# A change to a kernel

A Trainium2 kernel in raw Bass. Each change is traced through the code before it is run; then its result is given, and at the end why.

## The inputs

From the reference program:

~~~python
kernel_name = 'mk_prb_d1_jaxref_r4_476f96'
~~~

The reference program's inputs, by name, type and shape:

~~~text
L0_attn_u: float32 [1, 2048, 512]
L0_attn_in_proj_w: float32 [2320, 512]
L0_attn_conv_w: float32 [1280, 4]
L0_attn_conv_b: float32 [1280]
L0_attn_dt_bias: float32 [16]
L0_attn_A_log: float32 [16]
L0_attn_D_skip: float32 [16]
L0_attn_norm_w: float32 [1024]
L0_attn_out_proj_w: float32 [512, 1024]
L0_ffn_w_gate_router: float32 [8, 512]
L0_ffn_w_gate_proj: float32 [8, 192, 512]
L0_ffn_w_up_proj: float32 [8, 192, 512]
L0_ffn_w_down_proj: float32 [8, 512, 192]
~~~

## The kernel

This version passes the check below. Parts that the changes do not touch are left out, as marked.

~~~python
from contextlib import ExitStack
import concourse.bass as bass
from concourse import mybir
ALU = mybir.AluOpType
ACT = mybir.ActivationFunctionType
AX = mybir.AxisListType
F32 = mybir.dt.float32
F32R = mybir.dt.float32r
BF16 = mybir.dt.bfloat16
U32 = mybir.dt.uint32
I32 = mybir.dt.int32
SIZES = {F32: 4, F32R: 4, BF16: 2, U32: 4, I32: 4}
P = 128
TOKENS, D = 2048, 512
KD = D // P
INNER, STATE, HEADS, HD, TAPS = 1024, 128, 16, 64, 4
XB = INNER // P
CB = XB + 2
E, F = 8, 192
FH = F // 2
T = TOKENS // P
G = T // 2
GT = 2 * P
C = HEADS + E
HALO = TAPS - 1
# ... lines 26 to 39 left out
SLOT = 2 * GU + 2 * DW
PAIRS = ((True, 0), (True, 1), (True, 2), (False, 0), (True, 3), (True, 4), (False, 1), (False, 2), (False, 3))
# ... lines 42 to 48 stand in the diff
        self.nc, self.at, self.end = nc, start, end
    def __call__(self, name, shape, dt=F32):
# ... lines 51 to 67 left out
        eng.wait_ge(semaphore, n)
def static(i, *values):
# ... lines 70 to 77 stand in the diff
        def sem(name):
            return ctx.enter_context(nc.semaphore(name))
# ... lines 80 to 82 left out
        cs_d = dram("cs_d", (T, HEADS, P))
# ... lines 84 to 87 left out
        tri = sb("tri", [P, P])
        cs_tok = sb("cs_tok", [P, RING, HEADS])
        dt_tok = sb("dt_tok", [P, RING, HEADS])
        landed = Area(nc, sb.at, top)("landed", [1, J], I32)
        conv_w, conv_b = sb("conv_w", [P, CB, TAPS]), sb("conv_b", [P, CB])
        d_skip, norm_w = sb("d_skip", [P, XB]), sb("norm_w", [P, XB])
        ones, nhalf = sb("ones", [P, 1]), sb("nhalf", [P, 2])
# ... lines 95 to 98 left out
        bias_bc = sb("bias_bc", [P, HEADS])
        a_bc = sb("a_bc", [P, HEADS])
        sel = sb("sel", [2 * C, C])
# ... lines 102 to 117 left out
        w_as_read = Area(nc, slots_at, top)("w_as_read", [P, NP, 2, KD, 2 * P])
        whl = sb("whl", [P, NP, 2, KD, 2 * P], F32R)
        raw_at = sb.at
        raw = sb("raw", [P, CB, HALO + GT])
        xs = [sb("xs0", [P, CB, GT])]
# ... lines 123 to 131 left out
        wo = sb("wo", [P, XB, D])
        carry = sb("carry", [P, XB, 2, HD])
        e2 = sb("e2", [P, XB, P])
        tx = [sb(f"tx{i}", [P, 2, GT]) for i in range(2)]
# ... lines 136 to 147 left out
        wr_raw = Area(nc, xdd_at, top)("wr_raw", [P, KD, C])
# ... lines 149 to 192 left out
        rows_sb = rt[0:2 * HEADS, 0:P]
        x_in = [sem(f"x_in{i}") for i in range(2)]
        wr_in, ident_in_s, c_in, dt_in, tri_in_s = sem("wr_in"), sem("ident_in"), sem("c_in"), sem("dt_in"), sem("tri_in")
        sel_in_s, row_in_s, wo_in = sem("sel_in"), sem("row_in"), sem("wo_in")
        w_raw = [sem(f"w_raw{n}") for n in range(NP)]
        pad_out, tab_in_s = sem("pad_out"), sem("tab_in")
        zero_done, nh_done = sem("zero_done"), sem("nh_done")
        prep = sem("prep")
# ... lines 201 to 205 left out
        r_done, rt_done, j_done, lg_done = sem("r_done"), sem("rt_done"), sem("j_done"), sem("lg_done")
        soft, neg_done, ex_done, dt_done, da_done = sem("soft"), sem("neg_done"), sem("ex_done"), sem("dt_done"), sem("da_done")
# ... lines 208 to 214 stand in the diff
        e2_in, res_in = sem("e2_in"), sem("res_in")
        btr, btok_done, xtr, xdt_done = sem("btr"), sem("btok_done"), sem("xtr"), sem("xdt_done")
        dsub, dec_done, seg, me = sem("dsub"), sem("dec_done"), sem("seg"), sem("me")
        e2_done, cbt, cbm_done, m_done, xdd_done = sem("e2_done"), sem("cbt"), sem("cbm_done"), sem("m_done"), sem("xdd_done")
# ... lines 219 to 241 left out
        def columns(n):
            convolved, i = PAIRS[n]
# ... lines 244 to 263 left out
        def sync(sp):
            def load_x(q):
                need(sp, in_full, NP * (q - 1))
                sp.dma_start(x_of(q)[:, :, :], x_g[q]).then_inc(x_in[q % 2], 16)
            def load_w(n):
                sp.dma_start(w_as_read[:, n, 1, :, :], w_in[:, :, columns(n)]).then_inc(w_raw[n], 16)
            def store_xn(q):
                sp.wait_ge(xn_done, 2 * q + 2)
                sp.dma_start(xn_g[q], x_of(q)[:, :, :]).then_inc(xn_out[q % 2], 16)
            def store_rows(q):
                sp.wait_ge(rows_copied, q + 1)
                sp.dma_start(cs_rows[q], rows_sb).then_inc(cs_out, 16)
            def load_decays(t):
                sp.wait_ge(cs_out, 16 * (t // 2 + 1))
                need(sp, ydiag, 2 * (t - 1))
                sp.dma_start(m[t % 2][:, :, :], cs_d[t].unsqueeze(0).broadcast_to([P, HEADS, P])).then_inc(bc_in[t % 2], 16)
            def load_decays2(t):
                need(sp, yadd, t)
                for half in range(2):
                    sp.dma_start(e2[half * HD:(half + 1) * HD, :, :],
                                 cs_d[t][half * XB:(half + 1) * XB, :].unsqueeze(0).broadcast_to([HD, XB, P])
                                 ).then_inc(e2_in, 16)
            def load_res(t):
                need(sp, o_done, t)
                sp.dma_start(res[:, :], x_t[t]).then_inc(res_in, 16)
            def store(t):
# ... lines 290 to 314 stand in the diff
            store_rows(0)
# ... lines 316 to 321 stand in the diff
                    load_x(g + 2)
                if t + 1 < T:
# ... lines 324 to 326 left out
                if c == 0 and g + 2 < G:
                    store_xn(g + 2)
                if c == 0 and g + 1 < G:
# ... lines 330 to 333 left out
                if t == T - 3:
                    sp.wait_ge(in_full, NP * (G - 1))
                    sp.dma_start(tabc[:, :], tab_in.broadcast_to([P, TAB_N])).then_inc(tab_in_s, 16)
            sp.wait_ge(ydiag, 2 * T)
            load_expert(sp, 5)
            sp.wait_ge(ss, T)
            load_expert(sp, 6)
            load_expert(sp, 7)
            store(T - 1)
            sp.wait_ge(o_out, 16 * T)
            def may(j, par, r):
                if static(j, 1, 2):
                    sp.wait_ge(y_out[1 - par], 16)
                else:
                    sp.wait_ge(y_out[1 - par], sp.value_load(landed[0:1, bass.ds(j, 1)], min_val=16, max_val=8 * J + 16))
                sp.sem_inc(may_add, 1)
            sp.wait_ge(eidx_done, 3)
            for j in range(1, J):
                may(j, j % 2, j // 2)
        def load_expert(eng, e):
# ... lines 354 to 373 stand in the diff
                pool.dma_start(out[at:at + P, :], o[:, :]).then_inc(pad_out, 16)
            def sums(t):
# ... lines 376 to 385 left out
            for t in range(T):
# ... lines 387 to 402 left out
                pool.tensor_tensor(carry[:, :, :, :], carry[:, :, :, :], heads(cd, c), ALU.mult).then_inc(cdec, 1)
# ... lines 404 to 409 left out
                pool.wait_ge(inz_free, NZ * (g + 1))
# ... lines 411 to 429 left out
            pool.wait_ge(in_full, NP * G)
            for i in range(2):
                pool.wait_ge(xn_out[i], 16 * (G // 2))
# ... lines 433 to 444 left out
        def expert_high(act, e):
            act.wait_ge(ew_in[e], 32)
            act.copy(gu_hi(e), gu_lo(e).bitcast(F32)).then_inc(ew_hi, 1)
            act.copy(d_hi(e), d_lo(e).bitcast(F32)).then_inc(ew_hi, 1)
        def expert_low(dve, e):
            dve.wait_ge(ew_hi, 2 * e + 1)
            dve.tensor_tensor(gu_lo(e), gu_lo(e).bitcast(F32), gu_hi(e).bitcast(F32), ALU.subtract
                              ).then_inc(gu_lo_done, 1)
            dve.wait_ge(ew_hi, 2 * e + 2)
            dve.tensor_tensor(d_lo(e), d_lo(e).bitcast(F32), d_hi(e).bitcast(F32), ALU.subtract).then_inc(d_lo_done, 1)
        def turned_half(q, half):
            return (py if q == 1 else pxb)[half][:, :, :].rearrange("p (k a) l -> p k (a l)", k=2)
        def router_out(q):
            if q < 2:
                return po[0:2 * C, 0:GT], po[:, GT:GT + 2 * C]
            bank = pxb[0][:, :, :].rearrange("p b l -> p (b l)")
            return bank[0:2 * C, 0:GT], bank[:, GT:GT + 2 * C]
        def of_ring(ring, q):
            at = 2 * q % RING
# ... lines 464 to 471 stand in the diff
                    act.copy(xh[q % 2][:, 2 * half:2 * half + 2, :], turned_half(q, half)).then_inc(xh_done, 1)
# ... lines 473 to 479 stand in the diff
                act.wait_ge(j_done, q + 1)
                act.copy(lg[:, 2 * q:2 * q + 2, :].rearrange("p t c -> p (t c)"), router_out(q)[1]).then_inc(lg_done, 1)
            def step_exp(q):
                act.wait_ge(neg_done, q + 1)
                act.activation(ex[:, :, :], ex[:, :, :], ACT.Exp).then_inc(ex_done, 1)
# ... lines 485 to 491 stand in the diff
                        need(act, ctap, g * (3 * CB))
                        act.copy(raw[:, :, 0:HALO], raw[:, :, GT:GT + HALO]).then_inc(halo, 1)
                        act.wait_ge(halo, g + 1)
                    act.copy(raw[:, 2 * i:2 * i + 2, HALO:HALO + GT], bank[:, :, :]).then_inc(inx_free, 1)
                    act.wait_ge(inx_free, g * NX + i + 1)
                    for b in (2 * i, 2 * i + 1):
                        act.activation(xs[par][:, b, :], raw[:, b, 0:GT], ACT.Identity, bias=conv_b[:, b:b + 1],
# ... lines 499 to 510 stand in the diff
                need(act, cdec, t - 1)
                act.activation(dec[c][:, :], dec[c][:, :], ACT.Exp)
                act.activation(cd[c][:, :], m[c][:, :, P - 1], ACT.Exp).then_inc(dec_done, 1)
                act.wait_ge(dec_done, t + 1)
            def kernel_part(t, part, parts):
                c = t % 2
                for hd in range(HEADS * part // parts, HEADS * (part + 1) // parts):
                    act.activation(m[c][:, hd, :], m[c][:, hd, :], ACT.Relu, bias=cs_tok[:, t % RING, hd:hd + 1],
                                   scale=-1.0).then_inc(seg, 1)
                if part == parts - 1:
                    act.wait_ge(seg, t * HEADS + HEADS)
                    act.activation(m[c][:, :, :], m[c][:, :, :], ACT.Exp, scale=-1.0).then_inc(me, 1)
# ... lines 523 to 535 left out
            act.wait_ge(wr_in, 16)
# ... lines 537 to 575 stand in the diff
                more = t < T - 1
                prepares = g + 2 < G
                act.wait_ge(btr, t + 1)
                need(act, st, t)
                act.copy(btok[:, :], pk_b).then_inc(btok_done, 1)
                if t == T - 2:
# ... lines 582 to 587 stand in the diff
                act.activation(e2[:, :, :], e2[:, :, :], ACT.Exp).then_inc(e2_done, 1)
                if c == 1 and prepares:
                    router_rows(g + 2)
                if more:
                    decay_factors(t + 1)
                    kernel_part(t + 1, 0, 4)
                if t == T - 3:
                    act.wait_ge(b1, 1)
                    act.activation(t1[2][:, :], t1[2][:, :], ACT.Exp).then_inc(e1, 1)
# ... lines 597 to 602 left out
                for n in taken[1:2]:
                    stage(g + 1, n)
                if c == 1 and prepares:
                    scores(g + 2)
                if more:
                    kernel_part(t + 1, 1, 4)
                    kernel_part(t + 1, 2, 4)
                if c == 1 and prepares:
                    step_exp(g + 2)
                if c == 0 and prepares:
# ... lines 613 to 618 stand in the diff
                    for e in ((0, 1), (2, 3))[c]:
                        expert_high(act, e)
                for n in taken[3:]:
                    stage(g + 1, n)
            act.sem_inc(y_done, CR)
            def high(j, par):
                act.wait_ge(gtr, j + 1 + CR)
                act.copy(xgh[par][:, :, :], px[par][:, :, :]).then_inc(x_hi, 1)
            def result(j, par, r):
# ... lines 628 to 632 left out
                act.activation(yo[par][:, :], pd[par][:, :], ACT.Copy,
                               scale=prob[:, bass.ds(j, 1)]).then_inc(y_done, 1)
            def body(j, par, r):
                act.wait_ge(gu, j + 1)
                act.wait_ge(hg_done, j + CR)
                act.activation(th[:, :], pg[par][:, 0:F], ACT.Tanh, scale=0.5).then_inc(th_done, 1)
# ... lines 639 to 643 left out
                act.copy(hh[par][:, :, :], ph[par]).then_inc(h_hi, 1)
# ... lines 645 to 653 left out
        def vector(dve):
# ... lines 655 to 657 left out
            def statistics(q):
                dve.wait_ge(x_in[q % 2], 16 * (q // 2 + 1))
                need(dve, xn_done, 2 * (q - 1))
                for c in range(2):
                    dve.bn_stats(stats[q % 2][:, c, :], x_of(q)[:, c, :]).then_inc(bn_done, 1)
            def spread(q):
                st_q = stats[q % 2]
                dve.wait_ge(bn_done, 2 * q + 2)
                need(dve, rstdx_done, q)
                need(dve, xn_done, 2 * q)
                norm.step(dve.tensor_tensor(dif[:, :], st_q[:, :, 1], st_q[:, :, 4], ALU.subtract))
                norm.step(dve.scalar_tensor_tensor(out=veps[:, :], in0=st_q[:, :, 2], scalar=D * EPS, in1=st_q[:, :, 5],
                                                   op0=ALU.add, op1=ALU.add))
                norm.after()
                norm.step(dve.scalar_tensor_tensor(out=mean[:, :], in0=dif[:, :], scalar=-0.5, in1=st_q[:, :, 1],
                                                   op0=ALU.mult, op1=ALU.add))
                norm.after()
                norm.step(dve.scalar_tensor_tensor(out=dif[:, :], in0=dif[:, :], scalar=0.25, in1=dif[:, :],
                                                   op0=ALU.mult, op1=ALU.mult))
                norm.after()
                dve.scalar_tensor_tensor(out=veps[:, :], in0=veps[:, :], scalar=1.0 / D, in1=dif[:, :],
                                         op0=ALU.mult, op1=ALU.add).then_inc(veps_done, 1)
            def normalise(q):
                dve.wait_ge(rstdx_done, q + 1)
                norm.after()
                for c in range(2):
                    xx = x_of(q)[:, c, :]
                    dve.tensor_scalar(xx, xx, mean[:, c:c + 1], rstdx[:, c:c + 1], ALU.subtract, ALU.mult
                                      ).then_inc(xn_done, 1)
            def group_low(q):
                dve.wait_ge(turned, 2 * q + 2)
                if q >= 2:
                    dve.wait_ge(xn_out[q % 2], 16 * (q // 2 + 1))
                for half in range(2):
                    ks = slice(2 * half, 2 * half + 2)
                    dve.wait_ge(xh_done, 2 * q + half + 1)
# ... lines 694 to 702 stand in the diff
                    dve.wait_ge(lg_done, q + 1)
                    dve.wait_ge(dt_in, 32)
                    time.step(dve.tensor_tensor(v[:, :, :], lg[:, 2 * q:2 * q + 2, 0:HEADS],
                                                bias_bc[:, :].unsqueeze(1).broadcast_to([P, 2, HEADS]), ALU.add))
                elif n == 1:
                    dve.scalar_tensor_tensor(out=ex[:, :, :], in0=v[:, :, :], scalar=-1.0, in1=v[:, :, :],
                                             op0=ALU.mult, op1=ALU.min).then_inc(neg_done, 1)
                elif n == 2:
                    dve.wait_ge(ex_done, q + 1)
                    time.step(dve.tensor_scalar(den[:, :, :], ex[:, :, :], 2.0, None, ALU.add))
                elif n == 3:
                    time.step(dve.reciprocal(acc[:, :, :], den[:, :, :]))
                elif n == 4:
                    time.step(dve.tensor_tensor(s[:, :, :], ex[:, :, :], acc[:, :, :], ALU.mult))
                elif n == 5:
# ... lines 718 to 726 left out
                elif n == 15:
                    time.step(dve.tensor_scalar(v[:, :, :], v[:, :, :], 0.0, None, ALU.max))
                elif n == 16:
                    dve.scalar_tensor_tensor(out=of_ring(dt_tok, q), in0=acc[:, :, :], scalar=2.0, in1=v[:, :, :],
                                             op0=ALU.mult, op1=ALU.add).then_inc(dt_done, 1)
                else:
                    dve.wait_ge(a_done, 1)
                    dve.wait_ge(dt_done, q + 1)
                    need(dve, cum_done, q)
                    dve.scalar_tensor_tensor(out=da[:, :, :], in0=of_ring(dt_tok, q), scalar=-1.0,
                                             in1=a_bc[:, :].unsqueeze(1).broadcast_to([P, 2, HEADS]),
                                             op0=ALU.mult, op1=ALU.mult).then_inc(da_done, 1)
            def time_steps(q, first, last):
                for n in range(first, last):
# ... lines 741 to 747 stand in the diff
                            if k == 1:
                                dve.wait_ge(tap, g * CB + b + 1)
                            else:
                                dve.wait_ge(ctap, g * (3 * CB) + 6 * i + 2 * (k - 1) + (b - 2 * i) - 1)
                            dve.scalar_tensor_tensor(out=xs[par][:, b, :], in0=raw[:, b, k:k + GT],
                                                     scalar=conv_w[:, b, k:k + 1], in1=xs[par][:, b, :],
                                                     op0=ALU.mult, op1=ALU.add).then_inc(ctap, 1)
                else:
                    dve.wait_ge(tz_done, g * NZ + i + 1)
# ... lines 757 to 768 stand in the diff
                dve.wait_ge(cs_done, t // 2 + 1)
                need(dve, xdd_done, t - 1)
                dve.tensor_tensor(dec[c][:, :], m[c][:, :, P - 1], cs_tok[:, t % RING, :], ALU.subtract).then_inc(dsub, 1)
            def cumulated(q):
                if q == 0:
                    dve.wait_ge(cum_done, 1)
# ... lines 775 to 781 stand in the diff
                dve.tensor_scalar(var[:, :], pk_ss, 1.0 / INNER, 4 * EPS, ALU.mult, ALU.add).then_inc(var_done, 1)
# ... lines 783 to 794 left out
            sc = lg[:, :, HEADS:C]
            rank3 = row[:, ROW["rank"]].unsqueeze(1).broadcast_to([P, T, E])
            def per_tile(ap):
                return ap.unsqueeze(2).broadcast_to([P, T, E])
            def choose(part):
                if part == 0:
                    dve.wait_ge(in_full, NP * (G - 1))
                    dve.wait_ge(lg_done, G)
# ... lines 803 to 823 left out
                else:
# ... lines 825 to 832 left out
                    dve.tensor_tensor(m2[:, :], p2[:, :], m1[:, :], ALU.subtract).then_inc(b1, 1)
# ... lines 834 to 882 left out
            def table_row():
                def by_tile(ap):
                    return ap.unsqueeze(2).broadcast_to([P, 2 * T, J])
                dve.wait_ge(ctap, 3 * CB * G)
# ... lines 887 to 896 left out
            def table_place(k):
                dve.wait_ge(in_full, NP * G)
# ... lines 899 to 902 left out
            def table():
# ... lines 904 to 916 left out
                dve.tensor_tensor(idx[:, :], rows, pads, ALU.subtract).then_inc(idx_done, 1)
                dve.tensor_tensor(prob[:, :], prob[:, :], given(5), ALU.add).then_inc(prob_done, 1)
            def experts_of_tiles():
# ... lines 920 to 943 left out
                dve.wait_ge(ctap, 3 * CB * G)
                route.step(dve.scalar_tensor_tensor(out=ecmp[:, 1:J, 1], in0=ecmp[:, 1:J, 0], scalar=16.0,
# ... lines 946 to 992 stand in the diff
                tok = slice(c * P, (c + 1) * P)
                taken = TAKEN[c] if g < G - 1 else ()
                more = t < T - 1
                prepares = g + 2 < G
# ... lines 997 to 1024 left out
                for half in range(2):
                    dve.wait_ge(xtr, t * 2 + half + 1)
                    dve.tensor_tensor(
                        xdt[:, 4 * half:4 * half + 4, :, :], pxb[half][:, :, :].rearrange("p b (a d) -> p b a d", a=2),
                        dt_tok[:, t % RING, :].rearrange("p (a b) -> p b a", a=2)[:, 4 * half:4 * half + 4, :]
# ... lines 1030 to 1036 stand in the diff
                    spread(g + 2)
                if t == T - 1:
# ... lines 1039 to 1041 left out
                dve.wait_ge(cbm_done, t + 1)
                dve.tensor_tensor(m[c][:, :, :], m[c][:, :, :], cbm[:, :].unsqueeze(1).broadcast_to([P, HEADS, P]),
                                  ALU.mult).then_inc(m_done, 1)
                if more:
                    decay_differences(t + 1)
# ... lines 1047 to 1049 left out
                elif t == T - 2:
                    table_row()
                    table_place(0)
                elif t == T - 1:
# ... lines 1054 to 1059 stand in the diff
                    stage(g + 1, n)
                    if t == T - 4:
# ... lines 1062 to 1066 left out
                if c == 0 and g + 1 < G:
                    decay_rows(g + 1)
                if more:
                    decayed(0)
                if c == 1 and prepares:
                    time_steps(g + 2, 0, 2)
# ... lines 1073 to 1112 left out
            def low(j, par):
                dve.wait_ge(x_hi, j + 1)
                dve.tensor_tensor(xgl[par][:, :, :], px[par][:, :, :], xgh[par][:, :, :].bitcast(F32),
                                  ALU.subtract).then_inc(x_lo, 1)
            def body(j, par, r):
# ... lines 1118 to 1127 left out
                dve.tensor_tensor(hl[par][:, :, :], ph[par], hh[par][:, :, :].bitcast(F32),
                                  ALU.subtract).then_inc(h_lo, 1)
# ... lines 1130 to 1133 left out
            for j in range(5):
                body(j, j % 2, j // 2)
                if j < 4:
# ... lines 1137 to 1148 stand in the diff
                    pe.wait_ge(xdt_done, 2 * (2 * (q - 2)) + 2)
                for half in range(2):
# ... lines 1151 to 1156 left out
            def router(q):
                pe.wait_ge(xl_done, 2 * q + 2)
                pe.wait_ge(wr_done, 1)
                if q >= 2:
                    pe.wait_ge(xdt_done, 2 * (2 * (q - 2) + 1) + 2)
                elif q:
                    pe.wait_ge(lg_done, q)
                n = 0
                for half in (xh[q % 2], xl[q % 2]):
                    for k in range(KD):
                        mm = pe.matmul(router_out(q)[0], wrs[:, k, :], half[:, k, :], start=n == 0, stop=n == 2 * KD - 1)
                        n += 1
                mm.then_inc(r_done, 1)
            def join(q):
                pe.wait_ge(rt_done, q + 1)
                pe.wait_ge(sel_in_s, 16)
                for c in range(2):
                    mm = pe.matmul(router_out(q)[1][:, c * C:(c + 1) * C], rt[:, c * P:(c + 1) * P], sel[:, :],
                                   start=True, stop=True)
                mm.then_inc(j_done, 1)
            def cumulate(q):
                pe.wait_ge(da_done, q + 1)
                if q == 0:
                    pe.wait_ge(tri_in_s, 16)
                pe.matmul(pk_cum, tri[:, :], da[:, :, :].rearrange("p t h -> p (t h)"), start=True, stop=True
                          ).then_inc(cum_done, 1)
            def rows_of(q):
                pe.wait_ge(cs_done, q + 1)
# ... lines 1185 to 1191 stand in the diff
                    pair_free(g, n - 2)
                elif g:
                    pair_free(g - 1, NP - 2 + n)
                bank = pi[bank_of(g, n)]
                for hf in range(2):
# ... lines 1197 to 1203 stand in the diff
            def count_picks():
                ppos = pxb[1][:, :, :].rearrange("p b l -> p (b l)")[:, 0:(T + 1) * E].rearrange("p (t e) -> p t e", e=E)
# ... lines 1206 to 1209 left out
                for t in range(T):
                    mm = pe.matmul(ppos[:, t + 1:T + 1, :], ones_b[:, :], picks[:, t:t + 1, :].broadcast_to([P, T - t, E]),
                                   start=False, stop=t == T - 1)
                mm.then_inc(pos_done, 1)
            def tokens():
                pair_free(G - 1, NP - 1)
                pair_free(G - 1, NP - 2)
                pe.wait_ge(who_done, 5)
                given = pi[0][:, :, :].rearrange("p a l -> p (a l)")[:, 0:WHO * J]
                for n in range(2 * T):
                    if n % T == 0:
                        pe.wait_ge(place_done, n // T + 1)
                    mm = pe.matmul(given, place[:, n, :], who[:, n, :, :].rearrange("p c j -> p (c j)"),
                                   start=n == 0, stop=n == 2 * T - 1)
                mm.then_inc(tok_done, 1)
            def project(t):
# ... lines 1226 to 1228 left out
                if t == 0:
                    pe.wait_ge(wo_done, XB)
                for b in range(XB):
                    if t == T - 1 and b % 4 == 0:
                        pe.wait_ge(last_gate, b // 4 + 1)
                    mm = pe.matmul(po[:, :], y[:, b, :], wo[:, b, :], start=b == 0, stop=b == XB - 1)
                mm.then_inc(op, 1)
            def squares(t):
                pe.wait_ge(tree, 3 * t + 3)
# ... lines 1238 to 1259 stand in the diff
                par = g % 2
                tok = slice(c * P, (c + 1) * P)
                taken = TAKEN[c] if g < G - 1 else ()
                prepares = g + 2 < G
                def stages(n):
                    for k in taken[n:n + 1]:
                        stage(g + 1, k)
                def off(half):
                    need(pe, ye, t * 2 + half)
                    for b in range(4):
                        cols = carry[:, 4 * half + b, :, :].rearrange("p a d -> p (a d)")
                        mm = pe.matmul(py[0][:, b, :], cols, xs[par][:, XB + 1, tok], start=True, stop=True)
                    mm.then_inc(yoff, 1)
                def diag(half):
                    need(pe, yd, t * 2 + half)
                    for b in range(4):
                        for a in range(2):
                            mm = pe.matmul(py[1][a * HD:(a + 1) * HD, b, :], xdt[:, 4 * half + b, a, :],
                                           m[c][:, a * XB + 4 * half + b, :], start=True, stop=True)
                    mm.then_inc(ydiag, 1)
                pe.wait_ge(xs_done, g * NX + NX)
                need(pe, var_done, t - 1)
                need(pe, cbm_done, t)
                if t == 0:
                    pe.wait_ge(rows_copied, 1)
                elif c == 1 and g + 1 < G:
                    pe.wait_ge(rows_copied, g + 2)
                pe.transpose(pk_b, xs[par][:, XB, tok], ident[:, :]).then_inc(btr, 1)
                need(pe, cadd, t * 2)
                for half in range(2):
# ... lines 1290 to 1304 stand in the diff
                if t == T - 1:
                    off(0)
                pe.wait_ge(cbm_done, t + 1)
                if c == 0 and g + 1 < G:
# ... lines 1309 to 1311 left out
                if c == 0 and g + 1 < G:
                    rows_of(g + 1)
# ... lines 1314 to 1317 left out
                stages(2)
# ... lines 1319 to 1336 left out
                for half in range(2):
                    mm = pe.matmul(pxb[half][:, :, :].rearrange("p b l -> p (b l)"), btok[:, :],
                                   xdd[:, 4 * half:4 * half + 4, :, :].rearrange("p b a d -> p (b a d)"),
                                   start=True, stop=True)
                mm.then_inc(st, 1)
# ... lines 1342 to 1359 left out
            def gate_up(j, par, e):
# ... lines 1361 to 1365 left out
                for xx, ww in ((xgh, guh), (xgh, gul), (xgl, guh)):
                    for k in range(KD):
                        mm = pe.matmul(pg[par][:, 0:2 * F], xx[par][:, k, :], of(ww, e, k), start=n == 0, stop=n == 11)
                        n += 1
                mm.then_inc(gu, 1)
            def down_product(j, par, e):
# ... lines 1372 to 1377 left out
                for xx, ww in ((hh, dh), (hh, dl), (hl, dh)):
                    for k in range(2):
                        mm = pe.matmul(pd[par][:, :], xx[par][:, k, :], of(ww, e, k), start=n == 0, stop=n == 5)
                        n += 1
                mm.then_inc(down, 1)
# ... lines 1383 to 1429 left out
def kernel(**inputs):
# ... lines 1431 to 1452 left out
    arrays = {
# ... lines 1454 to 1470 left out
        "sel_in": np.ascontiguousarray(np.tile(np.eye(C, dtype=np.float32), (2, 1))),
# ... lines 1472 to 1479 left out
~~~

## The check

Each version is built for the chip and then run in the instruction-level simulator with its race detector on. The run must end, and the outputs must be finite and agree with the reference within bounds. A version can fail by a data race, a semaphore race, a deadlock, NaN or inf, wrong values, a read of memory that it has not written, or a refusal by the build. The simulator fills memory that was never written with NaN and refuses most reads of bytes that still belong to an earlier tile. The race detector takes semaphore waits and drains, with what follows from them, as order. Queue order serves between TensorE's matmuls and transposes, except in the row-tile case below; on another engine it does not order a compute instruction's write after an earlier compute instruction's read, whatever the distance. It also counts as data races, when nothing orders them, two engines on one PSUM bank and 32-partition quadrant, reads included; two matmuls from different row tiles of one tiling mode into one bank and quadrant; and two Pool instructions in which different Q7 cores both read or both write the same 16 partitions, the cores being counted from each operand's start partition. A wait on an engine's compute instruction covers its earlier compute instructions. Most reads of SBUF or PSUM bytes last written under another tensor's name are refused, padding included.

## Change 1, to the kernel above

~~~diff
--- before.py
+++ after.py
@@ -42,7 +42,7 @@
 NP = len(PAIRS)
 NX, NZ = CB // 2, XB // 2
 TAKEN = ((0, 1, 2, 3), (4, 5, 6, 7, 8))
-ON_POOL = (3, 5, 7, 8)
+FIRST = (0, 1, 2, 4, 5, 3, 6, 7, 8)
 RING = 8
 class Area:
     def __init__(self, nc, start, end):
@@ -70,8 +70,10 @@
     return isinstance(i, int) and i in values
 def bank_of(g, n):
     return (g * NP + n) % 2
-def low_before(n):
-    return sum((k in ON_POOL) == (n in ON_POOL) for k in range(n))
+def pair(g, n):
+    return PAIRS[weight(g, n)]
+def weight(g, n):
+    return n if g else FIRST[n]
 def block(nc, x, w_in, w_dtr, w_out, conv_w_in, conv_b_in, dt_bias, a_log, d_skip_in, norm_w_in, w_gu, w_down, ident_in,
           tri_in, row_in, part_in, sel_in, tab_in, out):
     with ExitStack() as ctx:
@@ -208,7 +210,7 @@
         a_done = sem("a_done")
         cum_done, cs_done, rows_done, rows_copied, cs_out = (sem("cum_done"), sem("cs_done"), sem("rows_done"),
                                                              sem("rows_copied"), sem("cs_out"))
-        w_hi, w_lo_d, w_lo_p, wo_done = sem("w_hi"), sem("w_lo_d"), sem("w_lo_p"), sem("wo_done")
+        w_hi, w_lo, wo_done = sem("w_hi"), sem("w_lo"), sem("wo_done")
         in_full, inx_free, inz_free, tz_done = sem("in_full"), sem("inx_free"), sem("inz_free"), sem("tz_done")
         halo, tap, ctap, txd, xs_done = sem("halo"), sem("tap"), sem("ctap"), sem("txd"), sem("xs_done")
         bc_in = [sem(f"bc_in{i}") for i in range(2)]
@@ -290,25 +292,21 @@
                 sp.wait_ge(o_done, t + 1)
                 sp.dma_start(out_t[t], o[:, :]).then_inc(o_out, 16)
             load_x(0)
+            sp.dma_start(wr_raw[:, :, :], w_dtr).then_inc(wr_in, 16)
             sp.dma_start(ident[:, :], ident_in).then_inc(ident_in_s, 16)
-            sp.dma_start(wr_raw[:, :, :], w_dtr).then_inc(wr_in, 16)
-            load_w(0)
-            load_w(1)
+            load_w(FIRST[0])
+            sp.dma_start(sel[:, :], sel_in).then_inc(sel_in_s, 16)
+            sp.dma_start(bias_bc[:, :], dt_bias.broadcast_to([P, HEADS])).then_inc(dt_in, 16)
+            sp.dma_start(a_bc[:, :], a_log.broadcast_to([P, HEADS])).then_inc(dt_in, 16)
+            sp.dma_start(tri[:, :], tri_in).then_inc(tri_in_s, 16)
+            load_w(FIRST[1])
             for to, of in ((conv_w[:, :, :], conv_w_in), (conv_b[:, :], conv_b_in), (d_skip[:, :], d_skip_in),
                            (norm_w[:, :], norm_w_in)):
                 sp.dma_start(to, of).then_inc(c_in, 16)
-            load_w(2)
             load_x(1)
-            sp.dma_start(sel[:, :], sel_in).then_inc(sel_in_s, 16)
-            sp.dma_start(bias_bc[:, :], dt_bias.broadcast_to([P, HEADS])).then_inc(dt_in, 16)
-            sp.dma_start(a_bc[:, :], a_log.broadcast_to([P, HEADS])).then_inc(dt_in, 16)
-            load_w(3)
-            load_w(4)
-            sp.dma_start(tri[:, :], tri_in).then_inc(tri_in_s, 16)
-            for n in range(5, NP):
-                load_w(n)
+            for n in range(2, NP):
+                load_w(FIRST[n])
             store_xn(0)
-            store_xn(1)
             sp.dma_start(wo[:, :, :], w_out).then_inc(wo_in, 16)
             sp.dma_start(row[:, :], row_in.broadcast_to([P, ROW_N])).then_inc(row_in_s, 16)
             sp.dma_start(part[:, :], part_in).then_inc(row_in_s, 16)
@@ -316,6 +314,7 @@
             load_decays(0)
             load_decays2(0)
             load_res(0)
+            store_xn(1)
             for t in range(T):
                 g, c = t // 2, t % 2
                 if c == 0 and g + 2 < G:
@@ -354,20 +353,17 @@
             eng.dma_start(gu_lo(e).bitcast(F32), w_gu[e].rearrange("p k n -> p (k n)")).then_inc(ew_in[e], 16)
             eng.dma_start(d_lo(e).bitcast(F32), w_down[e].rearrange("p k n -> p (k n)")).then_inc(ew_in[e], 16)
         def gpsimd(pool):
-            def weight_low(n):
-                pool.wait_ge(w_hi, n + 1)
-                pool.tensor_tensor(whl[:, n, 1, :, :], w_as_read[:, n, 1, :, :], whl[:, n, 0, :, :].bitcast(F32),
-                                   ALU.subtract).then_inc(w_lo_p, 1)
             def root(q):
                 pool.wait_ge(veps_done, q + 1)
                 pool.tensor_tensor(rstdx[:, :], veps[:, :], nhalf[:, :], ALU.pow).then_inc(rstdx_done, 1)
             pool.memset(nhalf[:, :], -0.5).then_inc(nh_done, 1)
+            pool.memset(ones[:, :], 1.0).then_inc(prep, 1)
+            pool.memset(raw[:, :, GT:GT + HALO], 0.0).then_inc(prep, 1)
+            pool.memset(carry[:, :, :, :], 0.0).then_inc(prep, 1)
             pool.memset(o[:, :], 0.0).then_inc(zero_done, 1)
             pool.wait_ge(nh_done, 1)
             root(0)
             root(1)
-            for n in ON_POOL:
-                weight_low(n)
             pool.wait_ge(zero_done, 1)
             for at in (TOKENS, TOKENS + P):
                 pool.dma_start(xn_d[at:at + P, :], o[:, :]).then_inc(pad_out, 16)
@@ -464,8 +460,9 @@
             return ring[:, at:at + 2, :]
         def scalar(act):
             def weight_high(n):
-                act.wait_ge(w_raw[n], 16)
-                act.copy(whl[:, n, 0, :, :], w_as_read[:, n, 1, :, :]).then_inc(w_hi, 1)
+                k = FIRST[n]
+                act.wait_ge(w_raw[k], 16)
+                act.copy(whl[:, k, 0, :, :], w_as_read[:, k, 1, :, :]).then_inc(w_hi, 1)
             def group_high(q):
                 for half in range(2):
                     act.wait_ge(turned, 2 * q + half + 1)
@@ -473,7 +470,7 @@
             def router_rows(q):
                 act.wait_ge(r_done, q + 1)
                 need(act, j_done, q)
-                if q >= 2:
+                if q:
                     act.wait_ge(cs_out, 16 * q)
                 act.copy(rt[:, :], router_out(q)[0]).then_inc(rt_done, 1)
             def scores(q):
@@ -485,7 +482,7 @@
             def stage(g, n):
                 par = g % 2
                 bank = pi[bank_of(g, n)]
-                convolved, i = PAIRS[n]
+                convolved, i = pair(g, n)
                 act.wait_ge(in_full, g * NP + n + 1)
                 if convolved:
                     if i == 0:
@@ -499,12 +496,14 @@
                                        scale=conv_w[:, b, 0:1]).then_inc(tap, 1)
                 else:
                     act.activation(zs[par][:, 2 * i:2 * i + 2, :], bank[:, :, :], ACT.Tanh, scale=0.5).then_inc(tz_done, 1)
-                convolved, i = PAIRS[n - 1]
-                if n and convolved:
-                    act.wait_ge(ctap, g * (3 * CB) + 6 * i + 6)
-                    if i >= 2 or g:
-                        act.wait_ge(xs_done, g * NX + i - 1)
-                    act.activation(tx[i % 2][:, :, :], xs[par][:, 2 * i:2 * i + 2, :], ACT.Tanh).then_inc(txd, 1)
+                if n and pair(g, n - 1)[0] and not (g == 0 and n == NX):
+                    gated(g, n - 1)
+            def gated(g, n):
+                par, i = g % 2, pair(g, n)[1]
+                act.wait_ge(ctap, g * (3 * CB) + 6 * i + 6)
+                if i >= 2 or g:
+                    act.wait_ge(xs_done, g * NX + i - 1)
+                act.activation(tx[i % 2][:, :, :], xs[par][:, 2 * i:2 * i + 2, :], ACT.Tanh).then_inc(txd, 1)
             def decay_factors(t):
                 c = t % 2
                 act.wait_ge(dsub, t + 1)
@@ -537,39 +536,42 @@
             act.copy(wrs[:, :, 0:C], wr_raw[:, :, :]).then_inc(wr_hi, 1)
             weight_high(0)
             group_high(0)
+            act.wait_ge(dt_in, 32)
+            act.activation(a_bc[:, :], a_bc[:, :], ACT.Exp).then_inc(a_done, 1)
+            router_rows(0)
             weight_high(1)
+            scores(0)
             weight_high(2)
-            router_rows(0)
-            weight_high(3)
+            step_exp(0)
             act.wait_ge(prep, 5)
             stage(0, 0)
-            scores(0)
+            weight_high(3)
+            stage(0, 1)
             weight_high(4)
-            stage(0, 1)
-            step_exp(0)
+            group_high(1)
+            stage(0, 2)
+            router_rows(1)
             weight_high(5)
-            group_high(1)
+            stage(0, 3)
+            decay_factors(0)
+            kernel_part(0, 0, 4)
+            scores(1)
+            stage(0, 4)
+            kernel_part(0, 1, 4)
+            step_exp(1)
+            kernel_part(0, 2, 4)
+            gated(0, NX - 1)
             weight_high(6)
-            stage(0, 2)
+            kernel_part(0, 3, 4)
+            stage(0, 5)
             weight_high(7)
-            act.wait_ge(dt_in, 32)
-            act.activation(a_bc[:, :], a_bc[:, :], ACT.Exp).then_inc(a_done, 1)
-            stage(0, 3)
+            stage(0, 6)
             weight_high(8)
-            router_rows(1)
-            stage(0, 4)
-            scores(1)
-            stage(0, 5)
-            step_exp(1)
-            stage(0, 6)
-            stage(0, 7)
-            stage(0, 8)
-            decay_factors(0)
-            kernel_part(0, 0, 1)
-            act.wait_ge(wo_in, 16)
-            act.wait_ge(c_in, 64)
-            for b in range(XB):
-                act.activation(wo[:, b, :], wo[:, b, :], ACT.Copy, scale=norm_w[:, b:b + 1]).then_inc(wo_done, 1)
+            def fold(first, last):
+                act.wait_ge(wo_in, 16)
+                act.wait_ge(c_in, 64)
+                for b in range(first, last):
+                    act.activation(wo[:, b, :], wo[:, b, :], ACT.Copy, scale=norm_w[:, b:b + 1]).then_inc(wo_done, 1)
             for t in range(T):
                 g, c = t // 2, t % 2
                 taken = TAKEN[c] if g < G - 1 else ()
@@ -582,6 +584,9 @@
                     act.wait_ge(in_full, NP * G)
                     for e in range(3):
                         load_expert(act, e)
+                if t == 0:
+                    stage(0, 7)
+                    stage(0, 8)
                 for n in taken[:1]:
                     stage(g + 1, n)
                 act.wait_ge(e2_in, 32 * (t + 1))
@@ -613,6 +618,8 @@
                     group_high(g + 2)
                 for n in taken[2:3]:
                     stage(g + 1, n)
+                if t == 0:
+                    fold(0, XB)
                 if more:
                     kernel_part(t + 1, 3, 4)
                 if t >= T - 2:
@@ -694,9 +701,10 @@
                     dve.tensor_tensor(xl[q % 2][:, ks, :], turned_half(q, half), xh[q % 2][:, ks, :].bitcast(F32),
                                       ALU.subtract).then_inc(xl_done, 1)
             def weight_low(n):
+                k = FIRST[n]
                 dve.wait_ge(w_hi, n + 1)
-                dve.tensor_tensor(whl[:, n, 1, :, :], w_as_read[:, n, 1, :, :], whl[:, n, 0, :, :].bitcast(F32),
-                                  ALU.subtract).then_inc(w_lo_d, 1)
+                dve.tensor_tensor(whl[:, k, 1, :, :], w_as_read[:, k, 1, :, :], whl[:, k, 0, :, :].bitcast(F32),
+                                  ALU.subtract).then_inc(w_lo, 1)
             def time_step(q, n):
                 time.after()
                 if n == 0:
@@ -741,7 +749,7 @@
                     time_step(q, n)
             def stage(g, n):
                 par = g % 2
-                convolved, i = PAIRS[n]
+                convolved, i = pair(g, n)
                 if convolved:
                     for k in range(1, TAPS):
                         for b in (2 * i, 2 * i + 1):
@@ -757,12 +765,14 @@
                     zz = zs[par][:, 2 * i:2 * i + 2, :]
                     dve.scalar_tensor_tensor(out=zz, in0=zz, scalar=1.0, in1=pi[bank_of(g, n)][:, :, :],
                                              op0=ALU.add, op1=ALU.mult).then_inc(inz_free, 1)
-                convolved, i = PAIRS[n - 1]
-                if n and convolved:
-                    dve.wait_ge(txd, g * NX + i + 1)
-                    xx = xs[par][:, 2 * i:2 * i + 2, :]
-                    dve.scalar_tensor_tensor(out=xx, in0=tx[i % 2][:, :, :], scalar=1.0, in1=xx, op0=ALU.add,
-                                             op1=ALU.mult).then_inc(xs_done, 1)
+                if n and pair(g, n - 1)[0] and not (g == 0 and n == NX):
+                    gated(g, n - 1)
+            def gated(g, n):
+                i = pair(g, n)[1]
+                dve.wait_ge(txd, g * NX + i + 1)
+                xx = xs[g % 2][:, 2 * i:2 * i + 2, :]
+                dve.scalar_tensor_tensor(out=xx, in0=tx[i % 2][:, :, :], scalar=1.0, in1=xx, op0=ALU.add,
+                                         op1=ALU.mult).then_inc(xs_done, 1)
             def decay_differences(t):
                 c = t % 2
                 dve.wait_ge(bc_in[c], 16 * (t // 2 + 1))
@@ -775,7 +785,7 @@
                 dve.tensor_copy(of_ring(cs_tok, q).rearrange("p t h -> p (t h)"), pk_cum).then_inc(cs_done, 1)
             def decay_rows(q):
                 dve.wait_ge(rows_done, q + 1)
-                dve.wait_ge(j_done, max(q + 1, 2))
+                dve.wait_ge(j_done, q + 1)
                 dve.tensor_copy(rows_sb, pk_rows).then_inc(rows_copied, 1)
             def variance(t):
                 dve.wait_ge(ss, t + 1)
@@ -946,47 +956,40 @@
                                                     in1=tabc[0:1, TAB["lag"]][:, 1:J], op0=ALU.mult, op1=ALU.add))
                 route.after()
                 dve.tensor_copy(landed[:, 1:J], ecmp[:, 1:J, 1]).then_inc(eidx_done, 1)
-            dve.memset(ones[:, :], 1.0).then_inc(prep, 1)
-            dve.memset(raw[:, :, GT:GT + HALO], 0.0).then_inc(prep, 1)
-            dve.memset(carry[:, :, :, :], 0.0).then_inc(prep, 1)
             statistics(0)
             spread(0)
-            weight_low(0)
-            normalise(0)
-            group_low(0)
             dve.wait_ge(wr_hi, 1)
             dve.tensor_tensor(wrs[:, :, C:2 * C], wr_raw[:, :, :], wrs[:, :, 0:C].bitcast(F32), ALU.subtract
                               ).then_inc(wr_done, 1)
+            normalise(0)
+            weight_low(0)
+            group_low(0)
             weight_low(1)
-            statistics(1)
-            spread(1)
+            time_steps(0, 0, 2)
             dve.wait_ge(c_in, 64)
             dve.tensor_scalar(conv_w[:, :, :], conv_w[:, :, :], 0.5, None, ALU.mult).then_inc(prep, 1)
             dve.tensor_scalar(conv_b[:, :], conv_b[:, :], 0.5, None, ALU.mult).then_inc(prep, 1)
             weight_low(2)
+            time_steps(0, 2, 18)
+            statistics(1)
+            spread(1)
+            stage(0, 0)
+            cumulated(0)
             normalise(1)
-            stage(0, 0)
-            time_steps(0, 0, 2)
+            weight_low(3)
+            decay_rows(0)
+            stage(0, 1)
             weight_low(4)
-            stage(0, 1)
-            time_steps(0, 2, 5)
+            stage(0, 2)
             group_low(1)
+            decay_differences(0)
+            stage(0, 3)
+            time_steps(1, 0, 2)
+            stage(0, 4)
+            weight_low(5)
+            time_steps(1, 2, 5)
+            gated(0, NX - 1)
             weight_low(6)
-            time_steps(0, 5, 10)
-            stage(0, 2)
-            time_steps(0, 10, 18)
-            stage(0, 3)
-            stage(0, 4)
-            time_steps(1, 0, 2)
-            stage(0, 5)
-            cumulated(0)
-            stage(0, 6)
-            decay_rows(0)
-            time_steps(1, 2, 10)
-            stage(0, 7)
-            time_steps(1, 10, 18)
-            stage(0, 8)
-            decay_differences(0)
             for t in range(T):
                 g, c = t // 2, t % 2
                 par = g % 2
@@ -1030,7 +1033,12 @@
                         .unsqueeze(3).broadcast_to([P, 4, 2, HD]), ALU.mult).then_inc(xdt_done, 1)
                 dve.wait_ge(cbt, t + 1)
                 dve.tensor_tensor(cbm[:, :], pk_cb, tri[:, :], ALU.mult).then_inc(cbm_done, 1)
-                if c == 0 and g + 1 < G:
+                if t == 0:
+                    stage(0, 5)
+                    weight_low(7)
+                    stage(0, 6)
+                    weight_low(8)
+                elif c == 0 and g + 1 < G:
                     cumulated(g + 1)
                 if c == 0 and prepares:
                     statistics(g + 2)
@@ -1054,6 +1062,11 @@
                     expert_low(dve, 0)
                 if c == 0 and prepares:
                     normalise(g + 2)
+                if t == 0:
+                    time_steps(1, 5, 18)
+                    stage(0, 7)
+                    stage(0, 8)
+                    cumulated(1)
                 if t == T - 4:
                     choose(0)
                 for n in taken[:2]:
@@ -1137,12 +1150,12 @@
                     expert_low(dve, j + 4)
             by_twos(dve, body, 5)
         def tensor(pe):
-            def conv_free(g, n):
-                pe.wait_ge(inx_free, NX * g + PAIRS[n][1] + 1)
-            def gate_free(g, n):
-                pe.wait_ge(inz_free, NZ * g + PAIRS[n][1] + 1)
             def pair_free(g, n):
-                conv_free(g, n) if PAIRS[n][0] else gate_free(g, n)
+                convolved, i = pair(g, n)
+                if convolved:
+                    pe.wait_ge(inx_free, NX * g + i + 1)
+                else:
+                    pe.wait_ge(inz_free, NZ * g + i + 1)
             def turn_group(q):
                 pe.wait_ge(xn_done, 2 * q + 2)
                 if q >= 2:
@@ -1185,7 +1198,7 @@
                 pe.transpose(pk_rows, of_ring(cs_tok, q).rearrange("p t h -> p (t h)"), ident[:, :]).then_inc(rows_done, 1)
             def stage(g, n):
                 if g == 0:
-                    pe.wait_ge(w_lo_p if n in ON_POOL else w_lo_d, low_before(n) + 1)
+                    pe.wait_ge(w_lo, n + 1)
                 if n == 0:
                     pe.wait_ge(xl_done, 2 * g + 2)
                 if n >= 2:
@@ -1197,7 +1210,7 @@
                     k3 = 0
                     for lo, xx in ((0, xh[g % 2]), (1, xh[g % 2]), (0, xl[g % 2])):
                         for k in range(KD):
-                            mm = pe.matmul(bank[:, hf, :], whl[:, n, lo, k, hf * P:(hf + 1) * P], xx[:, k, :],
+                            mm = pe.matmul(bank[:, hf, :], whl[:, weight(g, n), lo, k, hf * P:(hf + 1) * P], xx[:, k, :],
                                            start=k3 == 0, stop=k3 == 11)
                             k3 += 1
                 mm.then_inc(in_full, 1)
@@ -1238,22 +1251,18 @@
                 pe.matmul(pk_ss, ysq[:, 0, :], ones[:, :], start=True, stop=True).then_inc(ss, 1)
             pe.wait_ge(ident_in_s, 16)
             turn_group(0)
+            router(0)
+            join(0)
             stage(0, 0)
-            router(0)
             stage(0, 1)
-            join(0)
+            cumulate(0)
             turn_group(1)
             stage(0, 2)
+            rows_of(0)
+            router(1)
             stage(0, 3)
-            router(1)
+            join(1)
             stage(0, 4)
-            join(1)
-            stage(0, 5)
-            cumulate(0)
-            stage(0, 6)
-            rows_of(0)
-            stage(0, 7)
-            stage(0, 8)
             pe.wait_ge(prep, 5)
             for t in range(T):
                 g, c = t // 2, t % 2
@@ -1290,15 +1299,25 @@
                     for b in range(4):
                         tr = pe.transpose(pxb[half][:, b, :], xs[par][:, 4 * half + b, tok], ident[:, :])
                     tr.then_inc(xtr, 1)
-                stages(0)
+                if t == 0:
+                    stage(0, 5)
+                    stage(0, 6)
+                else:
+                    stages(0)
                 pe.wait_ge(btok_done, t + 1)
-                if c == 0 and g + 1 < G:
+                if t and c == 0 and g + 1 < G:
                     cumulate(g + 1)
                 pe.matmul(pk_cb, xs[par][:, XB, tok], xs[par][:, XB + 1, tok], start=True, stop=True).then_inc(cbt, 1)
                 if c == 1 and prepares:
                     router(g + 2)
                 if t == T - 3:
                     count_picks()
+                if t == 0:
+                    stage(0, 7)
+                    stage(0, 8)
+                    stages(0)
+                    pe.wait_ge(cbm_done, 1)
+                    cumulate(1)
                 stages(1)
                 if c == 1 and prepares:
                     join(g + 2)
~~~

### Trace

1. Hunks in diff order.
- `ON_POOL` gives way to `FIRST = (0,1,2,4,5,3,6,7,8)`. `low_before` gives way to `pair` and `weight`.
- `w_lo_d` and `w_lo_p` merge into `w_lo`.
- SP prologue loads are reordered. `store_xn(1)` moves behind `load_res(0)`.
- Pool loses `weight_low` and gains three memsets (`ones`, the tail of `raw`, `carry`) on `prep`.
- ACT: `weight_high` goes through `FIRST`. `router_rows` waits `cs_out` for q=1 too. `gated` is split out, the prologue is reordered, stages 7 and 8 move into t=0, and `fold` runs in t=0.
- DVE: `weight_low`, `gated` and `decay_rows` are changed. The prologue is reordered. Stages 5 to 8, `time_steps(1, 5, 18)` and `cumulated(1)` move inside t=0.
- PE: `pair_free` and the `whl` index are changed. Stages 5 to 8 and `cumulate(1)` move inside t=0.

2. Index mapping. For g=0, positions 0..8 give pairs T0, T1, T2, T3, T4, F0, F1, F2, F3. Convolved i rises 0..4 and gate i rises 0..3, so `inx_free`, `inz_free`, `ctap`, `tap` and `tz_done` keep rising in order. Stage(1,0) on PE calls `pair_free(0, 7)`, which is F2 and waits `inz_free` 3. Bank (9+0)%2=1 equals bank_of(0,7)=1. The mapping is consistent.

3. Weights. ACT's position n copies slot FIRST[n] and makes `w_hi` n+1. DVE subtracts the same slot after `w_hi` n+1. PE waits `w_lo` n+1 and reads `weight(0, n)`. DVE calls positions 0..6 in its prologue and 7 and 8 in t=0, each once and in order. The nine `load_w` calls cover each slot once.

4. Does the memset move lose order? `prep` still totals 3+2=5. ACT waits 5 before stage(0,0) touches `raw`, and PE waits 5 before `ones` and `carry`. Pool's own `wait_ge(zero_done, 1)` follows the `o` memset and covers the three earlier ones. Closed.

5. `gated` in the prologue. Stages n=1..4 gate i=0..3, n=5 is skipped, and `gated(0, NX - 1)` gates i=4 with `ctap` 30, `xs_done` 3 and `txd` 5. DVE mirrors it, so `xs_done` reaches 5 before PE's t=0 transposes. No double count arises.

6. Can the prologue hang?
- DVE's `decay_rows(0)` needs `rows_done` 1. PE reaches `rows_of(0)` after stage(0,2), which needs `w_lo` 3 and `inx_free` 1, and after turn_group(1), which needs `xn_done` 4. DVE's share is issued before `decay_rows(0)`, and `inx_free` 1 comes from ACT's stage(0,0).
- ACT's `router_rows(1)` needs `cs_out` 16. SP's `store_rows(0)` supplies it after `rows_copied` 1, and `store_xn(1)` now stands behind that.
- `scores(1)` needs `join(1)`, which follows `router(1)` (`xl_done` 4 from DVE's `group_low(1)`) and stage(0,3) (`w_lo` 4, `inx_free` 2). ACT and DVE get there.
- DVE's `time_steps(1, 2, 5)` needs `ex_done` 2. ACT's `step_exp(1)` needs `neg_done` 2, already issued by DVE.
No cycle is found here.

7. t=0 progress. PE's stage(0,6) needs `w_lo` 7, from the DVE prologue. PE's stage(0,7) needs `inz_free` 1 and `w_lo` 8. DVE gives both after `cbt` 1, which PE raises earlier. Stage(0,8) needs `inz_free` 2 and `w_lo` 9, also ahead of DVE's later waits. ACT's stage(1,0) then waits `in_full` 10, which needs `inz_free` 3 from DVE's stage(0,7), itself behind `normalise(2)`. That needs `rstdx_done` 3 from Pool's loop, whose deciding lines are left out. No cycle is shown.

8. The moved pair `cumulate(1)` and `cumulated(1)`. What orders DVE's read of `pk_cum` after the PE write? The body of `cumulated` is printed in full: `if q == 0: dve.wait_ge(cum_done, 1)`, then `dve.tensor_copy(of_ring(cs_tok, q)..., pk_cum)`. For q=1 it has no wait of its own. Before the change PE ran `cumulate(g + 1)` ahead of the matmul that raises `cbt`, and DVE called `cumulated(g + 1)` after `wait_ge(cbt, t + 1)`. That wait covered the earlier matmul.

9. In the new t=0, PE order is: `pk_cb` matmul with `cbt` 1, stage(0,7), stage(0,8), `stages(0)` = stage(1,0), `wait_ge(cbm_done, 1)`, `cumulate(1)`. The cumulate matmul now follows `cbt`, so the old cover is gone.

10. Is there another cover? After `cbt`, DVE runs stage(0,5), stage(0,6), the low parts, `statistics(2)`, `spread(2)`, the `m` product, `decay_differences(1)`, `normalise(2)`, `time_steps(1, 5, 18)`, stage(0,7), stage(0,8) and `cumulated(1)`.
- Step n=17 waits `need(dve, cum_done, q)` with q=1. Value 1 was reached by `cumulate(0)`.
- That same step raises `da_done` to 2, which `cumulate(1)` itself awaits, so nothing ahead of it can be evidence that `cumulate(1)` ran.
- Stages 7 and 8 wait `tz_done` 3 and 4, which follow `in_full` 8 and 9. Both stand before `cumulate(1)` on PE.
No wait reaches `cum_done` 2.

11. Timing makes the bad order real. PE starts stage(1,0) only at `inz_free` 3, after DVE's stage(0,7), and then has 24 matmuls of 256 columns to run. DVE has one gate product left (stage(0,8)) before the copy. The copy therefore very likely reads the old `pk_cum` while the write is still to come. Nothing orders PE's write after that read either: `da_done` and `cbm_done` both precede it. The Trainium skill's PSUM page states that engines on one bank and quadrant must be kept apart by semaphores, and here none does so.

12. Other places. `decay_rows(0)` waiting `j_done` 1 follows `router_rows(0)`'s write of `rt`, since `join(0)` awaits `rt_done` 1. ACT's `router_rows(1)` overwrites `rt` only after `cs_out` 16, so the store has read it. `fold` needs `wo_in` and `c_in` and ends in t=0, while `project(0)` waits `wo_done`. These close.

13. Weighing. The stale copy would also give wrong decays for group 1, but the unordered read and write of `pk_cum` exist on every schedule and are met at that access. A hang through the unseen Pool lines is only possible. The forecast is a data race between DVE's `cumulated(1)` and PE's `cumulate(1)`.

Verdict before the run: it fails with a data race (chance of passing: 4 in 100).

### Result

The version failed with a data race.

~~~text
PsumBankConflict: PSUM bank conflict (core 0): PE WRITE(pk) and the earlier DVE READ(pk) both use PSUM bank 6, partitions 0-31, and nothing orders them: the earlier instruction is DVE instruction #127 and engine PE is only synchronized with DVE instructions through #125.
Prior Instruction I-3019 : DVE TensorCopy out=[dt.float32@cs_tok_51_set+32:[[128, 128], [1, 32]]] in=[dt.float32@pk_set+128:[[512, 128], [1, 32]]]  update:S[cs_done]++1
Current Instruction I-5252 :  PE Matmult wait:S[da_done]>=2 out=[dt.float32@pk_set+128:[[512, 128], [1, 32]]] in=[dt.float32@step_da_73_set:[[32, 128], [1, 32]], dt.float32@tri_50_set:[[128, 128], [1, 128]]] start_tensor_calc=True stop_tensor_calc=True tile_size=(128, 128) tile_position=(0, 0)  update:S[cum_done]++1
~~~

## Trying a fix

Steps 8 to 11 found this. I-3019, DVE #127, is `cumulated(1)`; I-5252 is `cumulate(1)`, behind `da_done` 2. PE knows DVE only through #125, likely `stage(0, 7)`. The copy needs `cum_done` 2; waiting there keeps the moved matmul where the change put it.

~~~diff
--- before.py
+++ after.py
@@ -781,6 +781,5 @@
                 dve.tensor_tensor(dec[c][:, :], m[c][:, :, P - 1], cs_tok[:, t % RING, :], ALU.subtract).then_inc(dsub, 1)
             def cumulated(q):
-                if q == 0:
-                    dve.wait_ge(cum_done, 1)
+                dve.wait_ge(cum_done, q + 1)
                 dve.tensor_copy(of_ring(cs_tok, q).rearrange("p t h -> p (t h)"), pk_cum).then_inc(cs_done, 1)
             def decay_rows(q):
~~~

`cumulate(q)` makes `cum_done` q + 1, so each copy follows its write, and `rows_of(1)` awaits `cs_done` 2 before writing the bank again. The failed run had PE at `cumulate(1)` with DVE known only through #125, before the copy, so the new wait should close no cycle. For q of 2 and more the matmul precedes `cbt`, which DVE already awaits. The remaining risk is a later fault in the left-out lines of the loop that the race hid. Chance of passing: 80 in 100.

The patched version passed the check.

The pass confirms that `cumulated(1)` lacked only the wait for `cum_done` 2 and that the wait closes no cycle in the simulator; the patched version was not run on a chip. It cures the fault and keeps every moved call. From q=2 on the wait adds no order, since `cbt` already covers the matmul.

## Why change 1 failed

A DVE read of PSUM needs a wait that follows PE's write, as the race detector's rule on one bank and quadrant asks. Before the change `dve.wait_ge(cbt, t + 1)` gave that cover for q=1 without naming `cum_done`. A chip would be harmed: the early copy takes old decay sums, and the Trainium skill's PSUM page says overlapping accesses raise `PSUM_COLLISION`, colliding reads mostly returning wrong data (not run).

The trace in hindsight. The forecast was right, and by the real cause. Steps 8 to 10 decided it. Step 1 is wrong to say that `cumulate(1)` and `cumulated(1)` move inside t=0: both already ran in t=0, under `if c == 0 and g + 1 < G:`, and the change moves them later within it, as steps 8 and 9 treat them. Step 11 also foresaw the order the message shows, read before write; its 24 matmuls recount as 2 halves times 12. Step 7 left the Pool loop open because its lines are left out; the patched version, which differs from the failing one only in the wait in `cumulated`, shows no hang in the simulator. The stale values that step 13 names have the same cause and go with the same wait.

To carry over. When a PE write moves behind the matmul whose semaphore used to cover it, check that the consumer still has a wait that covers the write, whether on the write's own count or on a later increment that follows it, above all where the consumer waits explicitly for its first trip only.
